# A change to a kernel

A Trainium2 kernel in Tile. Each change is traced through the code before it is run; then its result is given, and at the end why.

## The inputs

From the reference program:

~~~python
kernel_name = 'mk_flamingo_gated_d1_seqx_r4_0f3247'
~~~

The reference program's inputs, by name, type and shape:

~~~text
x: float32 [16, 112, 256]
ctx_768: float32 [16, 375, 192]
mask_BxS2_bf1: bool [16, 375]
g_xattn: float32 [1]
g_ffn: float32 [1]
L0_xattn_Wq: float32 [256, 256]
L0_xattn_Wk: float32 [192, 256]
L0_xattn_Wv: float32 [192, 256]
L0_xattn_Wo: float32 [256, 256]
L0_ffn_router_w: float32 [8, 256]
L0_ffn_gate_w: float32 [8, 256, 512]
L0_ffn_gate_b: float32 [8, 512]
L0_ffn_up_w: float32 [8, 256, 512]
L0_ffn_up_b: float32 [8, 512]
L0_ffn_down_w: float32 [8, 512, 256]
L0_ffn_down_b: float32 [8, 256]
~~~

## The kernel

This version passes the check below. Parts that the changes do not touch are left out, as marked.

~~~python
from contextlib import ExitStack
import concourse.bass as bass
import concourse.tile as tile
from concourse import mybir
from concourse.masks import make_identity
from concourse._compat import with_exitstack
F32 = mybir.dt.float32
I32 = mybir.dt.int32
AF = mybir.ActivationFunctionType
ALU = mybir.AluOpType
AX = mybir.AxisListType
PSUM = bass.MemoryType.PSUM
def merge(*lists):
    order = [
        ((i + 0.5) / len(steps), n, i) for n, steps in enumerate(lists) for i in range(len(steps))
    ]
    for _, n, i in sorted(order):
        lists[n][i]()
@with_exitstack
def kernel_body(
    ctx: ExitStack,
    tc: tile.TileContext,
# ... lines 23 to 26 left out
    g_ffn: bass.AP,
    wq: bass.AP,
    wk: bass.AP,
    wv: bass.AP,
# ... lines 31 to 39 left out
):
    nc = tc.nc
    B, N, D = x.shape
    C, M = ctxT.shape[1], ctxT.shape[2]
    H, HD = 16, 16
    E, _, F = gate_w.shape
    KD = D // 128
    CW = C - 128
    NG = H // 4
    R_MAX, R_MASK = HD, HD + 1
    KC = 125
    NKC = M // KC
    NF = F // 128
    T = B * N
    TOP = 2
    BLK = 128
    CAP = T
    NBLK = TOP * T // BLK + E - 1
    BMAX = CAP // BLK
    FIRST = B - 5
    NA = -(-(TOP * FIRST * N - E * (BLK - 1)) // BLK)
    NB = NBLK - NA
    MAIN = NB - 3
    SURE = -(-(TOP * T - E * (BLK - 1)) // BLK) - NA
    WB = 2 * F + D
    EPS = 1e-5
    BIG = 1e30
    PE, SP = mybir.EngineType.PE, mybir.EngineType.SP
    DVE, ACT = mybir.EngineType.DVE, mybir.EngineType.Activation
    POOL = mybir.EngineType.Pool
    const = ctx.enter_context(tc.tile_pool(name="const", bufs=1))
    small = ctx.enter_context(tc.tile_pool(name="small", bufs=2))
    wpool = ctx.enter_context(tc.tile_pool(name="w", bufs=1))
    dram = ctx.enter_context(tc.tile_pool(name="dram", bufs=1, space=bass.MemoryType.DRAM))
    normed = dram.tile([T, D], F32, name="normed", tag="normed")
    routed = dram.tile([E * CAP, 2], F32, name="routed", tag="routed")
    total = dram.tile([T + BLK, D], F32, name="total", tag="total")
    bias_d = dram.tile([E, WB], F32, name="bias_d", tag="bias_d")
    wg = wpool.tile([128, E, KD, F], F32, name="wg", tag="wg")
    wu = wpool.tile([128, E, KD, F], F32, name="wu", tag="wu")
    wd = wpool.tile([128, E, NF, D], F32, name="wd", tag="wd")
    def load_w(e):
        return [
            lambda: nc.scalar.dma_start(
                out=wg[:, e], in_=gate_w[e].rearrange("(k p) f -> p k f", p=128)
            ),
            lambda: nc.scalar.dma_start(
                out=wu[:, e], in_=up_w[e].rearrange("(k p) f -> p k f", p=128)
            ),
            lambda: nc.scalar.dma_start(
                out=wd[:, e], in_=down_w[e].rearrange("(k p) d -> p k d", p=128)
            ),
        ]
    ident = const.tile([128, 128], F32)
    make_identity(nc, ident)
    mhalf = const.tile([128, 1], F32)
    nc.gpsimd.memset(mhalf, -0.5)
    tiny = const.tile([128, 1], F32)
    nc.gpsimd.memset(tiny, 1e-9)
    rwT = const.tile([128, KD, E], F32)
    ones = const.tile([128, 128], F32)
    nc.gpsimd.memset(ones, 1.0)
    ahead = const.tile([N, N], F32)
    nc.gpsimd.affine_select(
        out=ahead, in_=ones[:N, :N], compare_op=ALU.is_gt, fill=0.0, base=0,
        pattern=[[1, N]], channel_multiplier=-1,
    )
    region = const.tile([128, E], F32)
    for e in range(E):
        nc.gpsimd.memset(region[:, e : e + 1], float(e * CAP))
    number_i = const.tile([N, B], I32)
    nc.gpsimd.iota(number_i, pattern=[[N, B]], base=0, channel_multiplier=1)
    number = const.tile([N, B], F32)
    nc.gpsimd.tensor_copy(number, number_i)
    lane_i = const.tile([128, 1], I32)
    nc.gpsimd.iota(lane_i, pattern=[[0, 1]], base=0, channel_multiplier=1)
    lane = const.tile([128, 1], F32)
    nc.gpsimd.tensor_copy(lane, lane_i)
    index_i = const.tile([128, NBLK], I32)
    nc.gpsimd.iota(index_i, pattern=[[1, NBLK]], base=0, channel_multiplier=0)
    index = const.tile([128, NBLK], F32)
    nc.gpsimd.tensor_copy(index, index_i)
    upto = const.tile([128, E, E], F32)
    nc.gpsimd.affine_select(
        out=upto, in_=ones[:, : E * E].rearrange("p (e i) -> p e i", i=E),
        compare_op=ALU.is_ge, fill=0.0, base=0, pattern=[[1, E], [-1, E]], channel_multiplier=0,
    )
    clear = const.tile([128, D], F32)
    nc.gpsimd.memset(clear, 0.0)
    counts = [const.tile([N, E], F32, name=f"counts{i}") for i in range(2)]
    nc.gpsimd.memset(counts[0], 0.0)
    with tc.tile_pool(name="lconst", bufs=1) as lc, tc.tile_pool(
        name="l2", bufs=2
    ) as l2, tc.tile_pool(name="pt", bufs=3) as ptp, tc.tile_pool(
        name="ps_s", bufs=2, space=PSUM
    ) as ps_s, tc.tile_pool(name="ps_m", bufs=3, space=PSUM) as ps_m, tc.tile_pool(
        name="ps_o", bufs=1, space=PSUM
    ) as ps_o, tc.manual_schedule(engines={PE, SP, DVE, ACT}), ExitStack() as room:
        ac = room.enter_context(tc.tile_pool(name="aconst", bufs=1))
        a2 = room.enter_context(tc.tile_pool(name="a2", bufs=2))
        ctx_tiles, xas, xss = {}, {}, {}
        def load_wide(tile, rows):
            nc.sync.dma_start(out=tile[:, 0, :], in_=rows[:128])
            for i in range(2):
                nc.sync.dma_start(out=tile[i * CW : (i + 1) * CW, 1, :], in_=rows[128:])
        def load_ctx(b):
            c = a2.tile([128, 2, M], F32, name=f"c_{b}", tag="c", bufs=3)
            load_wide(c, ctxT[b])
            ctx_tiles[b] = c
        def load_xa(b, q=nc.sync):
            xas[b] = a2.tile([N, D], F32, name=f"xa_{b}", tag="xa", bufs=3)
            q.dma_start(out=xas[b], in_=x[b])
        def load_xs(b):
            xss[b] = l2.tile([N, D], F32, name=f"xs_{b}", tag="xs", bufs=3)
            nc.sync.dma_start(out=xss[b], in_=x[b])
        mu = ac.tile([B, M], mybir.dt.uint8)
        nc.sync.dma_start(out=mu, in_=mask)
        load_xa(0, nc.scalar)
        load_ctx(0)
        stage_q = ac.tile([128, KD, D], F32, name="stage_q")
        nc.scalar.dma_start(out=stage_q, in_=wq.rearrange("(k p) d -> p k d", p=128))
        wk_sb = ac.tile([128, 2, D], F32)
        load_wide(wk_sb, wk)
        load_xa(1, nc.scalar)
        load_ctx(1)
        wv_sb = ac.tile([128, 2, D], F32)
        load_wide(wv_sb, wv)
        load_xa(2, nc.scalar)
        gates = const.tile([128, 2], F32)
        wo_sb = lc.tile([128, KD, D], F32)
        stage_b = ac.tile([128, 2, E * NF], F32, name="stage_b")
        def load_more():
            nc.sync.dma_start(out=gates[:, 0:1], in_=g_xattn.partition_broadcast(128))
            nc.sync.dma_start(out=gates[:, 1:2], in_=g_ffn.partition_broadcast(128))
            nc.sync.dma_start(out=wo_sb, in_=wo.rearrange("(k p) d -> p k d", p=128))
            nc.sync.dma_start(out=rwT, in_=routerT.rearrange("(k p) e -> p k e", p=128))
            nc.sync.dma_start(out=stage_b[:, 0, :], in_=gate_bT)
            nc.sync.dma_start(out=stage_b[:, 1, :], in_=up_bT)
            nc.sync.dma_start(out=bias_d[:, 2 * F :], in_=down_b)
            nc.sync.dma_start(out=total[T : T + BLK], in_=clear)
            nc.sync.dma_start(
                out=routed.rearrange("(p r) w -> p (r w)", p=128),
                in_=clear[:, : E * CAP * 2 // 128],
            )
        wqp = ac.tile([128, KD * H, 32], F32)
        nc.gpsimd.memset(wqp, 0.0)
        nc.gpsimd.tensor_copy(
            wqp[:, :, 0:HD], stage_q.rearrange("p k (h d) -> p (k h) d", d=HD)
        )
        id4 = ident.rearrange("p (r d) -> p r d", d=32)
        row_max = ac.tile([128, 1], F32)
        nc.vector.reduce_sum(row_max, id4[:, :, R_MAX], axis=AX.X)
        row_mask = ac.tile([128, 1], F32)
        nc.vector.reduce_sum(row_mask, id4[:, :, R_MASK], axis=AX.X)
        k_sb = [
            (lc if i == (B - 1) % 3 else ac).tile([128, NG, M], F32, name=f"k{i}")
            for i in range(3)
        ]
        v_sb = [
            (lc if i == (B - 1) % 2 else ac).tile([KC, NKC, H // 2, 3, HD], F32, name=f"v{i}")
            for i in range(2)
        ]
        mt = ac.tile([N, NG, 4, 32], F32)
        def set_keys(i):
            nc.scalar.copy(
                k_sb[i].rearrange("p g m -> p (g m)"), row_max.to_broadcast([128, NG * M])
            )
        set_keys(0)
        scrap = lc.tile([1, 1], F32)
        iota_e = lc.tile([N, E], F32)
        valid = ac.tile([B, 1], F32)
        nc.vector.reduce_max(valid, mu, axis=AX.X)
        valid_b = ac.tile([B, 128], F32)
        nc.vector.tensor_copy(valid_b, valid.to_broadcast([B, 128]))
        low = ac.tile([B, 1], F32)
        nc.vector.tensor_scalar(low, valid, BIG, None, ALU.mult)
        vps = ps_m.tile([128, 512], F32, name="vps", tag="m")
        nc.tensor.transpose(vps[:, :B], valid_b, ident[:B, :B])
        q_scale = ac.tile([128, B], F32)
        mb = ac.tile([B, M], F32)
        tg = const.tile([128, 2], F32)
        def bias_rows():
            for i in range(2):
                bps = ps_m.tile([128, 512], F32, name=f"bps{i}", tag="m")
                nc.tensor.transpose(bps[: E * NF, :128], stage_b[:, i, :], ident)
                bsb = small.tile([E * NF, 128], F32, name=f"bsb{i}", tag=f"bsb{i}", bufs=1)
                nc.scalar.copy(bsb, bps[: E * NF, :128])
                nc.sync.dma_start(
                    out=bias_d[:, i * F : (i + 1) * F].rearrange("e (k p) -> e k p", p=128),
                    in_=bsb,
                )
        st = [{} for _ in range(B)]
        pairs = [{} for _ in range(B // 2)]
        def apart(ins, b, what):
            if b >= FIRST:
                tc.declare_no_dep(ins.ins, group=what + "_first", reason="rows of others")
                tc.add_to_no_dep_group(what + "_late", ins.ins)
        def first(ins, j, what):
            if j < NA:
                tc.declare_no_dep(ins.ins, group=what + "_late", reason="rows of others")
                tc.add_to_no_dep_group(what + "_first", ins.ins)
        def ln_stats(s, src):
            stats = small.tile([N, nc.vector.BN_STATS_DIM], F32, name="stats", tag="stats")
            nc.vector.bn_stats(stats, src)
            s["mv"] = small.tile([N, nc.vector.BN_AGGR_DIM], F32, name="mv", tag="mv", bufs=4)
            nc.vector.bn_aggr(s["mv"], stats)
            ve = small.tile([N, 1], F32, name="ve", tag="ve")
            nc.vector.tensor_scalar_add(ve, s["mv"][:, 1:2], EPS)
            s["rstd"] = small.tile([N, 1], F32, name="rstd", tag="rstd", bufs=4)
            nc.gpsimd.tensor_tensor(s["rstd"], ve, mhalf[:N], ALU.pow)
        def ln_apply(s, src, dst):
            nc.vector.tensor_scalar(
                dst, src, s["mv"][:, 0:1], s["rstd"], ALU.subtract, ALU.mult
            )
        def norm_a(b):
            ln_stats(st[b], xas[b])
        def norm_b(b):
            st[b]["xn"] = a2.tile([N, D], F32, name=f"xn_{b}", tag="xn")
            ln_apply(st[b], xas[b], st[b]["xn"])
        def turn_x(b):
            pr = pairs[b // 2]
            if b % 2 == 0:
                pr["xnT"] = a2.tile([128, KD, 2, N], F32, name=f"xnT_{b}", tag="xnT")
            ps = ps_m.tile([128, 512], F32, name=f"xt_{b}", tag="m")
            for k in range(KD):
                nc.tensor.transpose(
                    ps[:, k * N : (k + 1) * N],
                    st[b]["xn"][:, k * 128 : (k + 1) * 128],
                    ident[:N, :N],
                )
            nc.scalar.activation(
                pr["xnT"][:, :, b % 2, :],
                ps[:, : KD * N].rearrange("p (k n) -> p k n", n=N),
                AF.Copy,
                scale=q_scale[:, b : b + 1],
            )
        def queries(b):
            pr, u = pairs[b // 2], b % 2
            if u == 0:
                pr["q1"] = a2.tile([128, NG, 2 * N], F32, name=f"q1_{b}", tag="q1")
            ps = ps_m.tile([128, 512], F32, name=f"q_{b}", tag="m")
            for j in range(2):
                g = 2 * u + j
                for k in range(KD):
                    nc.tensor.matmul(
                        ps[:, j * 2 * N : (j + 1) * 2 * N],
                        lhsT=wqp[:, k * H + 4 * g : k * H + 4 * g + 4, :],
                        rhs=pr["xnT"][:, k],
                        start=(k == 0),
                        stop=(k == KD - 1),
                    )
            nc.vector.tensor_scalar(
                pr["q1"][:, 2 * u : 2 * u + 2, :],
                ps[:, : 4 * N].rearrange("p (j n) -> p j n", j=2),
                row_mask,
                None,
                ALU.add,
            )
        def masks(b):
            for r in range(4):
                row = 32 * r + R_MASK
                nc.sync.dma_start(
                    out=k_sb[b % 3][row : row + 1],
                    in_=mb[b : b + 1].unsqueeze(1).to_broadcast([1, NG, M]),
                )
        def keys(b, j):
            c = ctx_tiles[b]
            if j == 0:
                st[b]["kc"] = a2.tile([128, 2, M], F32, name=f"kc_{b}", tag="kc", bufs=1)
            ps = st[b]["kp", j] = ps_m.tile([128, 512], F32, name=f"kp_{b}_{j}", tag="m")
            nc.tensor.matmul(
                ps[:, :M], lhsT=wk_sb[:, 0, j * 128 : (j + 1) * 128], rhs=c[:, 0, :],
                start=True, stop=False,
            )
        def keys_end(b):
            c = ctx_tiles[b]
            for j in range(2):
                rows = slice(j * CW, (j + 1) * CW)
                nc.tensor.matmul(
                    st[b]["kp", j][:, :M],
                    lhsT=wk_sb[rows, 1, j * 128 : (j + 1) * 128],
                    rhs=c[rows, 1, :],
                    start=False, stop=True,
                )
            for j in range(2):
                keys_out(b, j)
        def keys_out(b, j):
            ps = st[b]["kp", j]
            nc.scalar.copy(st[b]["kc"][:, j, :], ps[:, :M])
            if j == 1:
                kt, kc = k_sb[b % 3], st[b]["kc"]
                for r in range(4):
                    for gh in range(2):
                        q = nc.scalar if b == 0 and gh else nc.sync
                        q.dma_start(
                            out=kt[32 * r : 32 * r + HD, gh : NG : 2, :],
                            in_=kc[64 * gh + 16 * r : 64 * gh + 16 * r + HD],
                        )
        def values(b, chunks):
            ct = ctx_tiles[b]
            pss = []
            for c in chunks:
                ps = ps_m.tile([128, 512], F32, name=f"vp_{b}_{c}", tag="m")
                pss.append(ps)
                nc.tensor.matmul(
                    ps[:KC, :D], lhsT=ct[:, 0, c * KC : (c + 1) * KC], rhs=wv_sb[:, 0, :],
                    start=True, stop=False,
                )
            for i, (c, ps) in enumerate(zip(chunks, pss)):
                rows = slice(i * CW, (i + 1) * CW)
                nc.tensor.matmul(
                    ps[:KC, :D],
                    lhsT=ct[rows, 1, c * KC : (c + 1) * KC],
# ... lines 353 to 355 left out
            for c, ps in zip(chunks, pss):
                nc.scalar.copy(
                    v_sb[b % 2][:, c, :, 0:3:2, :],
                    ps[:KC, :D].rearrange("p (h t d) -> p h t d", t=2, d=HD),
                )
        def maxima(b, u):
            g, rp = divmod(u, 2)
            q1, kt = pairs[b // 2]["q1"], k_sb[b % 3]
            ps = ps_s.tile([128, 2, 512], F32, name=f"s_{b}_{u}", tag="s")
            def head(j):
                rows = slice(32 * (2 * rp + j), 32 * (2 * rp + j) + 32)
                nc.tensor.matmul(
                    ps[:N, j, :M],
                    lhsT=q1[rows, g, (b % 2) * N : (b % 2 + 1) * N],
                    rhs=kt[rows, g, :],
                    start=True,
                    stop=True,
                )
            def empty():
                nc.vector.reduce_max(
                    mt[:, g, 2 * rp : 2 * rp + 2, R_MAX], ps[:N, :, :M], axis=AX.X
                )
            return [lambda j=j: head(j) for j in range(2)], empty
        def q_less_max(b):
            ps = ps_m.tile([128, 512], F32, name=f"mt_{b}", tag="m")
            for g in range(NG):
                nc.tensor.transpose(
                    ps[:, g * N : (g + 1) * N],
                    mt[:, g].rearrange("p r d -> p (r d)"),
                    ident[:N, :N],
                )
            st[b]["q2"] = l2.tile([128, NG, N], F32, name=f"q2_{b}", tag="q2")
            nc.vector.tensor_tensor(
                st[b]["q2"],
                pairs[b // 2]["q1"][:, :, (b % 2) * N : (b % 2 + 1) * N],
                ps[:, : NG * N].rearrange("p (g n) -> p g n", n=N),
                ALU.subtract,
            )
        def scores(b, u):
            c, rp = divmod(u, 2)
            q2, kt = st[b]["q2"], k_sb[b % 3]
            ps = ps_s.tile([128, 2, 512], F32, name=f"st_{b}_{u}", tag="s")
            def group(g):
                for j in range(2):
                    rows = slice(32 * (2 * rp + j), 32 * (2 * rp + j) + 32)
                    nc.tensor.matmul(
                        ps[:KC, j, g * N : (g + 1) * N],
                        lhsT=kt[rows, g, c * KC : (c + 1) * KC],
                        rhs=q2[rows, g, :],
                        start=True,
                        stop=True,
                    )
            def empty():
                pt = st[b][u] = ptp.tile([KC, 2, NG * N], F32, name=f"pt_{b}_{u}", tag="pt")
                nc.scalar.activation(pt, ps[:KC, :, : NG * N], AF.Exp)
            return [lambda g=g: group(g) for g in range(NG)], empty
        def both(i, first, second):
            units = [
                what(i + shift, u) for what, shift, u in (first, second) if 0 <= i + shift < B
            ]
            merge(*(steps for steps, _ in units))
            for _, empty in units:
                empty()
        def weighted(b, c):
            if c == 0:
                st[b]["o"] = ps_o.tile([128, 512], F32, name=f"o_{b}", tag="o")
            o, vt = st[b]["o"], v_sb[b % 2]
            for g in range(NG):
                for r in range(4):
                    rp, j = divmod(r, 2)
                    nc.tensor.matmul(
                        o[32 * r : 32 * r + 32, g * N : (g + 1) * N],
                        lhsT=vt[:, c, 2 * g + rp, j : j + 2, :].rearrange("p t d -> p (t d)"),
                        rhs=st[b][2 * c + rp][:, j, g * N : (g + 1) * N],
                        start=(c == 0 and g == 0),
                        stop=(c == NKC - 1),
                        skip_group_check=True,
                    )
            if c == NKC - 1:
                st[b]["osb"] = l2.tile([128, NG * N], F32, name=f"osb_{b}", tag="osb", bufs=1)
                nc.scalar.copy(st[b]["osb"], o[:, : NG * N])
        def turn_o(b):
            s = st[b]
            ps = ps_m.tile([128, 512], F32, name=f"ot_{b}", tag="m")
            for g in range(NG):
                nc.tensor.transpose(
                    ps[:N, g * 128 : (g + 1) * 128], s["osb"][:, g * N : (g + 1) * N], ident
                )
            o4 = ps[:N, :].rearrange("p (h t d) -> p h t d", t=4, d=HD)
            rd = small.tile([N, H // 2, 2], F32, name="rd", tag="rd")
            nc.vector.reciprocal(rd, o4[:, :, 1:3, 0])
            s["on"] = l2.tile([N, H // 2, 2, HD], F32, name=f"on_{b}", tag="on", bufs=1)
            nc.vector.tensor_tensor(
                s["on"],
                o4[:, :, 0:4:3, :],
                rd.unsqueeze(3).to_broadcast([N, H // 2, 2, HD]),
                ALU.mult,
            )
        def turn_on(b):
            s = st[b]
            ps = ps_m.tile([128, 512], F32, name=f"ont_{b}", tag="m")
            on = s["on"].rearrange("p h t d -> p (h t d)")
            for k in range(KD):
                nc.tensor.transpose(
                    ps[:, k * N : (k + 1) * N], on[:, k * 128 : (k + 1) * 128], ident[:N, :N]
                )
            s["onT"] = l2.tile([128, KD * N], F32, name=f"onT_{b}", tag="onT", bufs=1)
            nc.scalar.copy(s["onT"], ps[:, : KD * N])
        def project(b):
            s, xb = st[b], xss[b]
            ps = ps_m.tile([128, 512], F32, name=f"pr_{b}", tag="m")
            for k in range(KD):
                nc.tensor.matmul(
                    ps[:N, :D],
                    lhsT=s["onT"][:, k * N : (k + 1) * N],
                    rhs=wo_sb[:, k, :],
                    start=(k == 0),
                    stop=(k == KD - 1),
                )
            nc.vector.scalar_tensor_tensor(
                xb, ps[:N, :D], tg[:N, 0:1], xb, ALU.mult, ALU.add
            )
            nc.sync.dma_start(out=total[b * N : (b + 1) * N], in_=xb)
            ln_stats(s, xb)
        def norm2(b):
            s = st[b]
            s["row"] = l2.tile([N, D], F32, name=f"row_{b}", tag="row")
            ln_apply(s, xss[b], s["row"])
            nc.sync.dma_start(out=normed[b * N : (b + 1) * N], in_=s["row"])
            s["ent"] = small.tile([N, TOP, 2], F32, name=f"ent_{b}", tag="ent", bufs=3)
            nc.gpsimd.tensor_copy(
                s["ent"][:, :, 0], number[:, b : b + 1].to_broadcast([N, TOP])
            )
        def turn_x2(b):
            s = st[b]
            ps = ps_m.tile([128, 512], F32, name=f"x2t_{b}", tag="m")
            for k in range(KD):
                nc.tensor.transpose(
                    ps[:, k * N : (k + 1) * N],
                    s["row"][:, k * 128 : (k + 1) * 128],
                    ident[:N, :N],
                )
            s["x2"] = l2.tile([128, KD * N], F32, name=f"x2_{b}", tag="x2", bufs=1)
            nc.scalar.copy(s["x2"], ps[:, : KD * N])
        def logits(b):
            s = st[b]
            lp = ps_m.tile([128, 512], F32, name=f"lg_{b}", tag="m")
            for k in range(KD):
                nc.tensor.matmul(
                    lp[:N, :E], lhsT=s["x2"][:, k * N : (k + 1) * N], rhs=rwT[:, k, :],
                    start=(k == 0), stop=(k == KD - 1),
                )
            mx = small.tile([N, 1], F32, name="mx", tag="mx")
            nc.vector.reduce_max(mx, lp[:N, :E], axis=AX.X)
            ex = small.tile([N, E], F32, name="ex", tag="ex")
            nc.vector.tensor_scalar(ex, lp[:N, :E], mx, None, ALU.subtract)
            s["exp_in"] = ex
        def logits_exp(b):
            s = st[b]
            s["ex"] = small.tile([N, E], F32, name="exx", tag="exx")
            nc.scalar.activation(s["ex"], s["exp_in"], AF.Exp)
        def choose(b):
            s = st[b]
            sm = small.tile([N, 1], F32, name="sm", tag="sm")
            nc.vector.reduce_sum(sm, s["ex"], axis=AX.X)
            nc.vector.reciprocal(sm, sm)
            pr = small.tile([N, E], F32, name="pr", tag="pr")
            nc.vector.tensor_scalar(pr, s["ex"], sm, None, ALU.mult)
            top = small.tile([N, 8], F32, name="top", tag="top")
            nc.vector.max(top, pr)
            which = small.tile([N, 8], mybir.dt.uint32, name="which", tag="which")
            nc.vector.max_index(which, top, pr)
            tot = small.tile([N, 1], F32, name="tot", tag="tot")
            nc.vector.scalar_tensor_tensor(
                tot, top[:, 0:1], top[:, 1:2], tiny[:N], ALU.add, ALU.add
            )
            nc.vector.reciprocal(tot, tot)
# ... lines 533 to 535 left out
            own = small.tile([N, TOP], F32, name="own", tag="own")
            nc.vector.tensor_copy(own, which[:, 0:TOP])
            s["ch"] = small.tile([N, TOP, E], F32, name="ch", tag="ch")
            nc.vector.tensor_tensor(
                s["ch"],
                iota_e.unsqueeze(1).to_broadcast([N, TOP, E]),
                own.unsqueeze(2).to_broadcast([N, TOP, E]),
                ALU.is_equal,
            )
            s["sel"] = small.tile([N, E], F32, name="sel", tag="sel")
            nc.vector.tensor_tensor(s["sel"], s["ch"][:, 0], s["ch"][:, 1], ALU.add)
        def place(b):
            s = st[b]
            pos = ps_m.tile([128, 512], F32, name=f"pos_{b}", tag="m")
            nc.tensor.matmul(pos[:N, :E], lhsT=ahead, rhs=s["sel"], start=True, stop=False)
            nc.tensor.matmul(
                pos[:N, :E], lhsT=ones[:N, :N], rhs=counts[b % 2], start=False, stop=True
            )
            nc.vector.tensor_tensor(counts[(b + 1) % 2], counts[b % 2], s["sel"], ALU.add)
            at = small.tile([N, E], F32, name="at", tag="at")
            nc.vector.tensor_tensor(at, pos[:N, :E], region[:N], ALU.add)
            both = small.tile([N, TOP, E], F32, name="both", tag="both")
            nc.vector.tensor_tensor(
                both, s["ch"], at.unsqueeze(1).to_broadcast([N, TOP, E]), ALU.mult
            )
            picked = small.tile([N, TOP], F32, name="picked", tag="picked")
            nc.vector.reduce_sum(picked, both, axis=AX.X)
            slot = small.tile([N, TOP], I32, name="slot", tag="slot")
            nc.vector.tensor_copy(slot, picked)
            for k in range(TOP):
                if b >= FIRST:
                    nc.gpsimd.memset(scrap, 0.0)
                ins = nc.gpsimd.indirect_dma_start(
                    out=routed,
                    out_offset=bass.IndirectOffsetOnAxis(slot[:, k : k + 1], 0),
                    in_=s["ent"][:, k, :],
                    in_offset=None,
                )
                tc.declare_no_dep(
# ... lines 575 to 581 left out
        def fetch(i):
            if 0 <= i + 2 < B and i + 2 > 1:
                load_ctx(i + 2)
            if 0 < i + 1 < B:
                masks(i + 1)
            if 2 < i + 6 < B:
                load_xa(i + 6)
            if 0 <= i - 1 < B:
                load_xs(i - 1)
            if i >= 1:
                for _ in range(2):
                    if bulk:
                        bulk.pop(0)()
        def tm(t, m):
            return both, (scores, -1, t), (maxima, 0, m)
        order = [
            (keys, 1, 0), (q_less_max, -1), (keys, 1, 1), (choose, -4), (queries, 2),
            (norm_a, 5), (keys_end, 1),
            tm(0, 1), (turn_o, -2), (turn_x2, -3), (turn_x, 4),
            tm(1, 0), (turn_on, -2), (place, -4), (norm_b, 5), (values, 0, (0, 1)),
            tm(2, 3), (weighted, -1, 0), (logits, -3), (logits_exp, -3),
            tm(3, 2), (project, -2),
            tm(4, 5), (weighted, -1, 1), (norm2, -2),
            tm(5, 4), (values, 0, (2,)),
            (both, (maxima, 0, 6), (maxima, 0, 7)), (weighted, -1, 2),
        ]
        norm_a(0)
        nc.vector.tensor_scalar_mul(q_scale, vps[:, :B], HD**-0.5)
        norm_a(1)
        norm_b(0)
        norm_b(1)
        nc.vector.tensor_scalar(mb, mu, 1.0, low, ALU.subtract, ALU.mult)
        masks(0)
        for b in range(3, 5):
            load_xa(b)
        turn_x(0)
        turn_x(1)
        keys(0, 0)
        keys(0, 1)
        keys_end(0)
        norm_a(2)
        norm_b(2)
        norm_a(3)
        nc.gpsimd.memset(mt, 0.0)
        norm_b(3)
        for i in range(2):
            nc.gpsimd.memset(v_sb[i], 1.0)
        nc.gpsimd.tensor_copy(iota_e, index[:N, :E])
        load_xa(5)
        set_keys(1)
        queries(0)
        queries(1)
        fetch(0)
        keys(1, 0)
        keys(1, 1)
        keys_end(1)
        set_keys(2)
        load_more()
        first_order = [
            (both, (maxima, 0, 0), (maxima, 0, 1)), (values, 0, (0, 1)), (norm_a, 4),
            (both, (maxima, 0, 2), (maxima, 0, 3)), (turn_x, 2),
            (both, (maxima, 0, 4), (maxima, 0, 5)), (turn_x, 3), (values, 0, (2,)), (norm_b, 4),
            (both, (maxima, 0, 6), (maxima, 0, 7)), (queries, 2), (turn_x, 4), (norm_a, 5),
            (norm_b, 5),
        ]
        plan = {}
        def row_counts():
            ps = ps_m.tile([128, 512], F32, name="cps", tag="m")
            nc.tensor.matmul(
                ps[:, :E], lhsT=ones[:N, :], rhs=counts[plan["n"] % 2], start=True, stop=True
            )
            return ps[:, :E]
        def sums_of(rows, factor, out, name):
            sums = lc.tile([128, E, E], F32, name=name)
            nc.vector.scalar_tensor_tensor(
                sums, upto, factor, rows.unsqueeze(1).to_broadcast([128, E, E]),
                ALU.mult, ALU.mult,
            )
            nc.vector.reduce_sum(out, sums, axis=AX.X)
        def whole_blocks(nb, count, most, name):
            more = lc.tile([128, E, most], F32, name=name)
            full = [128, E, most]
            nc.vector.scalar_tensor_tensor(
                more,
                index[:, 1 : most + 1].unsqueeze(1).to_broadcast(full),
                float(BLK),
                count.unsqueeze(2).to_broadcast(full),
                ALU.mult,
                ALU.is_le,
            )
            nc.vector.reduce_sum(nb, more, axis=AX.X)
        first_a = lc.tile([128, NA], I32)
        expert_a = lc.tile([128, NA], I32)
        base_a = lc.tile([128, E], F32)
        taken = lc.tile([128, E], F32)
        behind = lc.tile([128, E], F32)
        nb_a = lc.tile([128, E], F32)
        end_a = lc.tile([128, E], F32)
        begin_a = lc.tile([128, E], F32)
        past_a = lc.tile([128, NA, E], F32)
        own_a = lc.tile([128, NA, E], F32)
        at_a = lc.tile([128, NA], F32)
        def plan_first():
            full = [128, NA, E]
            pa = {}
            def rows():
                plan["n"] = FIRST
                pa["count"] = row_counts()
            return [
# ... lines 691 to 694 left out
                lambda: nc.vector.tensor_tensor(
                    past_a,
                    end_a.unsqueeze(1).to_broadcast(full),
                    index[:, :NA].unsqueeze(2).to_broadcast(full),
                    ALU.is_le,
                ),
                lambda: nc.vector.reduce_sum(at_a, past_a, axis=AX.X),
                lambda: nc.vector.tensor_scalar(expert_a, at_a, float(E - 1), None, ALU.min),
                lambda: nc.vector.scalar_tensor_tensor(
                    base_a, begin_a, -float(BLK), region, ALU.mult, ALU.add
                ),
                lambda: nc.vector.tensor_scalar(
                    own_a[:, :, 0:1], past_a[:, :, 0:1], -1.0, 1.0, ALU.mult, ALU.add
                ),
                lambda: nc.vector.tensor_tensor(
                    own_a[:, :, 1:E], past_a[:, :, 0 : E - 1], past_a[:, :, 1:E], ALU.subtract
                ),
                lambda: nc.vector.tensor_tensor(
                    own_a, own_a, base_a.unsqueeze(1).to_broadcast(full), ALU.mult
                ),
                lambda: nc.vector.reduce_sum(at_a, own_a, axis=AX.X),
                lambda: nc.vector.scalar_tensor_tensor(
                    first_a, index[:, :NA], float(BLK), at_a, ALU.mult, ALU.add
                ),
            ]
        def plan_taken():
            nc.vector.tensor_scalar(behind, begin_a, float(NA), None, ALU.min)
            nc.vector.scalar_tensor_tensor(
                taken, end_a, float(NA), behind, ALU.min, ALU.subtract
            )
            nc.vector.scalar_tensor_tensor(
                behind, taken, float(BLK), region, ALU.mult, ALU.add
            )
        bs = [{} for _ in range(NBLK)]
        ents = lc.tile([BLK, NBLK, 2], F32, name="ents")
        toks = lc.tile([BLK, NBLK], I32, name="toks")
        LEAD = 4
        columns = {"a": (first_a, expert_a)}
        def of_block(j):
            return ("a", j) if j < NA else ("b", j - NA)
        def load_list(j):
            which, n = of_block(j)
            at = nc.values_load(
                columns[which][0][0:1, n : n + 1],
                engines=[SP], min_val=0, max_val=E * CAP - BLK,
            )
            first(
                nc.sync.dma_start(out=ents[:, j, :], in_=routed[bass.ds(at, BLK), :]), j, "lists"
            )
        def tokens(j, n):
            nc.vector.tensor_copy(toks[:, j : j + n], ents[:, j : j + n, 0])
        def gather(j):
            bs[j]["x"] = ptp.tile([BLK, D], F32, name=f"x_{j}", tag="x", bufs=LEAD + 1)
            nc.gpsimd.indirect_dma_start(
                out=bs[j]["x"],
                out_offset=None,
                in_=normed[: FIRST * N] if j < NA else normed,
                in_offset=bass.IndirectOffsetOnAxis(toks[:, j : j + 1], 0),
            )
        plan_steps = []
        for i in range(B):
# ... lines 756 to 762 left out
            if i == B - 1:
                for j in range(NA):
                    load_list(j)
            for what, *args in order if i else first_order:
                if what is both:
                    both(i, *args)
                elif 0 <= i + args[0] < B:
                    what(i + args[0], *args[1:])
                if what is place and i + args[0] == FIRST - 1:
                    plan_steps = plan_first()
                    plan_steps.pop(0)()
                elif what is both:
                    for step in plan_steps[:4]:
                        step()
                    plan_steps = plan_steps[4:]
                    groups += 1
                    if i == B - 1 and groups == 5:
                        tokens(0, NA)
                        for j in range(LEAD):
                            gather(j)
        q_less_max(B - 1)
        room.close()
        rp = room.enter_context(tc.tile_pool(name="rows", bufs=3))
        hp = room.enter_context(tc.tile_pool(name="h", bufs=2))
        room.enter_context(tc.manual_schedule(engines={POOL}))
        def load_bias(j):
            which, n = of_block(j)
            ex = nc.values_load(
                columns[which][1][0:1, n : n + 1], engines=[SP], min_val=0, max_val=E - 1
            )
            bs[j]["b"] = rp.tile([BLK, WB], F32, name=f"b_{j}", tag="b", bufs=4)
            nc.sync.dma_start(
                out=bs[j]["b"],
                in_=bias_d[bass.ds(ex, 1)].partition_broadcast(BLK).rearrange("p o w -> p (o w)"),
            )
        pp = room.enter_context(tc.tile_pool(name="plan", bufs=1))
        E2 = 2 * E
        def column(name, n=1, d=None, dtype=F32):
            return pp.tile([128, n] if d is None else [128, n, d], dtype, name=name)
# ... lines 802 to 809 left out
        where, at, left, expert, here, aside = (
            column(n, NB) for n in ("where", "at", "left", "expert", "here", "aside")
        )
# ... lines 813 to 815 left out
        tos = pp.tile([BLK, MAIN - SURE], I32, name="tos")
        aimed = column("aimed", MAIN - SURE)
        V = nc.vector
        def by_column(t):
            return t.unsqueeze(1).to_broadcast([128, NB, E2])
        def by_part(t):
            return t.unsqueeze(2).to_broadcast([128, NB, E2])
        def plan_lanes():
            V.tensor_scalar(spare, lane, float(T), None, ALU.add)
            V.tensor_scalar(spare_n, spare, -1.0, None, ALU.mult)
            V.tensor_scalar(sizes[:, E:], region, 0.0, float(BLK), ALU.mult, ALU.add)
        def plan_rest():
            def rows():
                plan["n"] = B
                V.tensor_copy(count, row_counts())
            def experts():
                parts = [128, NB, 2, E]
                V.tensor_tensor(
                    work.rearrange("p n (h e) -> p n h e", e=E),
                    own.rearrange("p n (h e) -> p n h e", e=E),
                    index[:, :E].unsqueeze(1).unsqueeze(1).to_broadcast(parts),
                    ALU.mult,
                )
            return [
# ... lines 840 to 842 left out
                lambda: V.scalar_tensor_tensor(
                    rest, whole_n, -float(BLK), count, ALU.mult, ALU.add
                ),
                lambda: V.tensor_scalar(sized[:, :E], rest, 0.0, None, ALU.is_gt),
                lambda: sums_of(sized[:, :E], 1.0, ends[:, :E], "sums_r"),
                lambda: sums_of(sized[:, E:], 1.0, ends[:, E:], "sums_w"),
                lambda: V.tensor_scalar(
                    ends[:, E:], ends[:, E:], ends[:, E - 1 : E], None, ALU.add
                ),
                lambda: V.tensor_tensor(begins, ends, sized, ALU.subtract),
                lambda: V.tensor_scalar(over, ends[:, E2 - 1 :], -float(MAIN), None, ALU.add),
                lambda: V.tensor_scalar(back, over, 0.0, None, ALU.min),
                lambda: V.tensor_scalar(where, index[:, :NB], back, None, ALU.add),
# ... lines 856 to 880 left out
        def targets(j, n):
            tokens(j, n)
            n = min(n, NA + MAIN - SURE - j)
            if n > 0:
                m = slice(j - NA, j - NA + n)
                V.tensor_tensor(aimed[:, m], ents[:, j : j + n, 0], here[:, m], ALU.mult)
                V.tensor_tensor(tos[:, m], aimed[:, m], aside[:, m], ALU.add)
        def turn(j):
            s = bs[j]
            ps = ps_m.tile([128, 512], F32, name=f"bx_{j}", tag="m")
            for k in range(KD):
                nc.tensor.transpose(
                    ps[:, k * BLK : (k + 1) * BLK], s["x"][:, k * 128 : (k + 1) * 128], ident
                )
            s["xT"] = rp.tile([128, KD, BLK], F32, name=f"xT_{j}", tag="xT")
            nc.scalar.copy(s["xT"].rearrange("p k n -> p (k n)"), ps[:, : KD * BLK])
        def gate(j):
            s = bs[j]
            which, n = of_block(j)
            s["e"] = nc.values_load(
                columns[which][1][0:1, n : n + 1], engines=[PE], min_val=0, max_val=E - 1
            )
            s["ps"] = ps_s.tile([128, 2, 512], F32, name=f"gu_{j}", tag="s")
            product(j, 0, wg)
        def product(j, i, w):
            s = bs[j]
            for k in range(KD):
                nc.tensor.matmul(
                    s["ps"][:, i, :F],
                    lhsT=s["xT"][:, k, :],
                    rhs=w[:, bass.ds(s["e"], 1), k, :].rearrange("p o f -> p (o f)"),
                    start=(k == 0),
                    stop=(k == KD - 1),
                )
        def up(j):
            product(j, 1, wu)
            gated(j)
            upped(j)
        def with_bias(j, i):
            s = bs[j]
            nc.vector.tensor_tensor(
                s["gu"][:, i], s["ps"][:, i, :F], s["b"][:, i * F : (i + 1) * F], ALU.add
            )
        def gated(j):
            s = bs[j]
            s["gu"] = hp.tile([BLK, 2, F], F32, name=f"gu_{j}", tag="gu")
            with_bias(j, 0)
            s["sg"] = hp.tile([BLK, F], F32, name=f"sg_{j}", tag="sg")
            nc.scalar.activation(s["sg"], s["gu"][:, 0], AF.Tanh, scale=0.5)
        def upped(j):
            s = bs[j]
            with_bias(j, 1)
            gu, sg = s["gu"], s["sg"]
            nc.vector.scalar_tensor_tensor(sg, sg, 1.0, gu[:, 0], ALU.add, ALU.mult)
            s["h"] = hp.tile([BLK, F], F32, name=f"h_{j}", tag="h")
            nc.vector.tensor_tensor(s["h"], sg, gu[:, 1], ALU.mult)
            s["pb"] = hp.tile([BLK, D], F32, name=f"pb_{j}", tag="pb", bufs=3)
            nc.scalar.activation(
                s["pb"], s["b"][:, 2 * F :], AF.Copy, scale=ents[:, j, 1:2]
            )
        def turn_h(j):
            s = bs[j]
            ps = ps_m.tile([128, 512], F32, name=f"ht_{j}", tag="m")
            for f in range(NF):
                nc.tensor.transpose(
                    ps[:, f * BLK : (f + 1) * BLK], s["h"][:, f * 128 : (f + 1) * 128], ident
                )
            s["hT"] = hp.tile([128, NF, BLK], F32, name=f"hT_{j}", tag="hT")
            nc.scalar.activation(
                s["hT"].rearrange("p k n -> p (k n)"), ps[:, : NF * BLK], AF.Copy, scale=0.5
            )
        def down(j):
            s = bs[j]
            pd = ps_m.tile([128, 512], F32, name=f"pd_{j}", tag="m")
# ... lines 955 to 962 left out
            y = hp.tile([BLK, D], F32, name=f"y_{j}", tag="y", bufs=4)
# ... lines 964 to 984 left out
        FULL, LAST = NA + MAIN - SURE, NA + MAIN
# ... lines 986 to 1001 left out
            def begin(j=j):
                gate(j)
                turn(j + 1)
            pieces += [begin, lambda j=j: up(j), lambda j=j: others(j)]
        def ending():
            j = LAST - 1
            gate(j)
            gated(j)
            down(j - 2)
            turn_h(j - 1)
            product(j, 1, wu)
            upped(j)
            down(j - 1)
            turn_h(j)
            down(j)
        pieces.append(ending)
        def blocks(n):
            for _ in range(n):
                pieces.pop(0)()
        def exps(u):
            for step in (unit := scores(B - 1, u))[0]:
                step()
            unit[1]()
# ... lines 1025 to 1111 left out
def kernel(**inputs):
# ... lines 1113 to 1115 left out
    def bias_rows(a):
        e, f = a.shape
        return a.reshape(e * f // 128, 128).T
# ... lines 1119 to 1139 left out
    for name, v in given.items():
        v = np.ascontiguousarray(v)
        arrays[f"in_{name}_dram"] = v
        args.append(
            nc.dram_tensor(
# ... lines 1145 to 1147 left out
    args.append(nc.dram_tensor("out_dram", a["x"].shape, F32, kind="ExternalOutput").ap())
# ... lines 1149 to 1153 left out
~~~

## The check

Each version is built for the chip and then run in the instruction-level simulator with its race detector on. The run must end, and the outputs must be finite and agree with the reference within bounds. A version can fail by a data race, a semaphore race, a deadlock, NaN or inf, wrong values, a read of memory that it has not written, or a refusal by the build. The simulator fills memory that was never written with NaN and refuses most reads of bytes that still belong to an earlier tile. Tile gives a tile its slot at its first write; tiles of one tag take their slots in the order in which the code first writes them, while other ready work may be reordered; a deadlock over slots is found when the kernel is built.

## Change 1, to the kernel above

~~~diff
--- before.py
+++ after.py
@@ -595,14 +595,14 @@
         def tm(t, m):
             return both, (scores, -1, t), (maxima, 0, m)
         order = [
-            (keys, 1, 0), (q_less_max, -1), (keys, 1, 1), (choose, -4), (queries, 2),
+            (queries, 2), (keys, 1, 0), (q_less_max, -1), (keys, 1, 1), (choose, -4),
             (norm_a, 5), (keys_end, 1),
-            tm(0, 1), (turn_o, -2), (turn_x2, -3), (turn_x, 4),
-            tm(1, 0), (turn_on, -2), (place, -4), (norm_b, 5), (values, 0, (0, 1)),
+            tm(0, 1), (turn_o, -2), (values, 0, (2,)),
+            tm(1, 0), (turn_x2, -3), (turn_on, -2), (place, -4), (turn_x, 4), (norm_b, 5),
             tm(2, 3), (weighted, -1, 0), (logits, -3), (logits_exp, -3),
             tm(3, 2), (project, -2),
             tm(4, 5), (weighted, -1, 1), (norm2, -2),
-            tm(5, 4), (values, 0, (2,)),
+            tm(5, 4), (values, 0, (0, 1)),
             (both, (maxima, 0, 6), (maxima, 0, 7)), (weighted, -1, 2),
         ]
         norm_a(0)
~~~

### Trace

1. The diff has one hunk, inside `order`, used for every `i >= 1` (`order if i else first_order`).
   - `(queries, 2)` moves from after `choose` to the very front. It touches a PSUM tile of tag "m", `xnT` and tag "q1".
   - `(turn_x2, -3)` and `(turn_x, 4)` move from after `turn_o` to after `tm(1, 0)`. They touch tags "m", "x2" and "xnT".
   - `(values, 0, (2,))` moves up to after `turn_o`, and `(values, 0, (0, 1))` moves down to after `tm(5, 4)`. They touch tag "m" and `v_sb[i % 2]`.

2. Inputs of the moved `queries`. `queries(b)` reads `pr["xnT"][:, k]`, both halves of the pair, so an even b needs turn_x(b) and turn_x(b+1). At trip i, b = i+2, and turn_x(i+3) ran in trip i-1. At i=1, queries(3) needs turn_x(2) and turn_x(3), both in `first_order`. At i=2, queries(4) needs turn_x(4) from `first_order` and turn_x(5) from trip 1. The data is there.

3. Output slot of the moved `queries`. An even b runs `pr["q1"] = a2.tile([128, NG, 2 * N], F32, name=f"q1_{b}", tag="q1")`. No `bufs` is given, so the pool's `tc.tile_pool(name="a2", bufs=2)` rules: two slots. The first write is `nc.vector.tensor_scalar(pr["q1"][...], ...)`, on DVE.

   Readers of a pair's q1 are `maxima(b, u)` on PE (trip b) and `q_less_max(b)`, which reads `pairs[b // 2]["q1"]` in `nc.vector.tensor_tensor(st[b]["q2"], ...)` on DVE, in trip b+1. For pair (0, 1) the last reader is q_less_max(1), in trip 2.

   By hand:
   - Before the loop: queries(0) takes slot 0 for q1_0; queries(1) writes its other half.
   - i=0: `first_order` has `(queries, 2)`, so queries(2) takes slot 1 for q1_2.
   - i=1, new order: queries(3) has u=1 and fills q1_2; then q_less_max(0) reads q1_0.
   - i=2, new order: queries(4) has u=0 and needs a slot for q1_4. q1_0 still awaits q_less_max(1), now the third entry of the same trip. q1_2 still awaits maxima(2), later in trip 2.

   Both slots are held by tiles whose remaining readers stand after the request.

4. Can something let q_less_max(1) run first? The whole loop is inside `tc.manual_schedule(engines={PE, SP, DVE, ACT})`, so PE and DVE take their code order. On DVE the tensor_scalar into q1_4 stands before the tensor_tensor of q_less_max(1). The tensor_scalar waits for the release of q1_0, and that release waits for the tensor_tensor behind it in the same in-order stream. The cycle is closed. Nothing on Pool takes part, so its freedom to reorder gives no way out.

   Under the old order, `(q_less_max, -1)` preceded `(queries, 2)`: at i=2 q_less_max(1) released q1_0, then q1_4 took its slot. Two slots were exactly enough only with that order.

5. Is trip 2 reached with b=4 in range? The guard is `0 <= i + args[0] < B`. `FIRST = B - 5` and `place` reaching FIRST-1 require B of at least 6, so queries(4) exists. Even a larger B only repeats the pattern at every even i.

6. PSUM tag "m", `bufs=3`. At the head of a trip queries now takes one bank and its DVE evacuation is near. Then keys(…,0), the transpose of q_less_max and keys(…,1) hold three at most, one emptied by DVE. That is lighter than before, when queries took a bank while both kp tiles were open.

7. The values move. `values(i, (2,))` writes `v_sb[i % 2][:, 2]`, last read by weighted(i-2, 2) at the end of trip i-1, which comes earlier. weighted(i, 0) reads chunks 0 and 1 from trip i+1, after their new place in trip i. Each call uses its own "m" tiles (one, then two). `ctx_tiles[i]` stays live to the later call: load_ctx(i+3) in trip i+1 comes after it. No fault here; `v_sb[b % 2][:, c, ...]` is printed.

8. turn_x and turn_x2. turn_x(i+4) for even i needs an xnT slot whose old pair was last read by queries(i+1) in trip i-1. turn_x2(i-3) reads "row" from norm2 in trip i-1, and logits(i-3) comes after it in `tm(2, 3)`'s wake. Both keep order.

9. Weighing. The single fault is the q1 slot cycle at trip 2, on DVE's fixed order, certain on any schedule that honours `manual_schedule`. It concerns waiting and not stale data, since the slot is not granted while q1_0 has a reader left. The forecast is a deadlock over slots, found when the kernel is built.

Verdict before the run: it deadlocks (chance of passing: 3 in 100).

### Result

The version deadlocked.

~~~text
DeadlockException: Deadlock detected!
Tile ent_3_1731 (needed by I-1732, InstTensorCopy from kernel.py::486) is waiting for a slot of tag 'ent' of pool 'small' (bufs=3); all of that tag's slots are held by ent_0_850, ent_1_1125, ent_2_1429.
Tile q1_4_662 (needed by I-668, InstTensorScalarPtr from kernel.py::291) is waiting for a slot of tag 'q1' of pool 'a2' (bufs=2); all of that tag's slots are held by q1_0_280, q1_2_406.
Tile kp_3_1_679 (needed by I-680, InstMatmult from kernel.py::310) is waiting for a slot of tag 'm' of pool 'ps_m' (bufs=3); all of that tag's slots are held by kp_3_0_670, mt_1_672, q_4_663.
If the tiles on a line above must be live at the same time, raise bufs= for their tag or give some of them another tag.
  line 1149, in kernel: with tile.TileContext(nc) as tc:
~~~

## Trying a fix

Steps 3 and 4 found this: `q1_4` (I-668) waits on both q1 slots, held by `q1_0` and `q1_2`. The lines for `kp_3_1` and `ent_3` follow from that stall. A repair must place `q_less_max(1)` before `queries(4)`; moving it first needs no extra SBUF.

~~~diff
--- before.py
+++ after.py
@@ -596,5 +596,5 @@
             return both, (scores, -1, t), (maxima, 0, m)
         order = [
-            (queries, 2), (keys, 1, 0), (q_less_max, -1), (keys, 1, 1), (choose, -4),
+            (q_less_max, -1), (queries, 2), (keys, 1, 0), (keys, 1, 1), (choose, -4),
             (norm_a, 5), (keys_end, 1),
             tm(0, 1), (turn_o, -2), (values, 0, (2,)),
~~~

At trip 2 `q_less_max(1)` performs the last read of `q1_0` before `q1_4` asks for its slot, and `queries` still precedes both `keys` calls and `choose`. The reads of `mt` follow the maxima of the previous trip. DVE empties the `mt` and `q` banks, leaving room for both `kp` tiles within three. The moved values and transposes keep their orders of reading; left-out lines are the remaining risk. Chance of passing: 92 in 100.

The patched version passed the check.

The run confirms the reordering for the check; on a chip it was not run. The patch cures the fault, and `queries` still precedes both `keys` calls. It gives up the very front place of `queries`, and it no longer leaves `queries` and `keys(…, 0)` as PE work between the last `maxima` and the transposes that read `mt`. "A repair must place" is false: `bufs=3` on "q1" would also break the cycle, if SBUF has room.

## Why change 1 failed

The check's description gives the rule: a tile gets its slot at its first write. Under `manual_schedule` that write, if its engine is a listed one, keeps its place in the code order of its engine, so the reader that frees a slot must not stand behind the write that waits for it on that engine. With two slots for "q1", the earlier order was protected by `(q_less_max, -1)` standing before `(queries, 2)`.

On a chip. The build stops while the instructions are being ordered, so no program exists and nothing reaches a chip.

The trace in hindsight. The trace's forecast was right, and by the right cause. Steps 3 and 4 decided it, and the run of the changed version bears them out.

Step 6 is false in "That is lighter than before". Four "m" tiles are requested over three slots in both orders: `q_4`, `kp_3_0`, `mt_1`, `kp_3_1` after the change, and `kp_3_0`, `mt_1`, `kp_3_1`, `q_4` before it. Each peaks at three, with one DVE release needed before the fourth.

The result settles that trip 2 is reached. The patched version keeps the moved `values`, `turn_x` and `turn_x2` entries and passes, which supports the conclusions of steps 7 and 8. Step 7 is inexact in "weighted(i, 0) reads chunks 0 and 1": `weighted(b, c)` reads only chunk `c`, so chunk 1 is read by `weighted(i, 1)`. Both calls stand in trip i+1, so its conclusion holds. No deciding step rested on left-out lines.

To carry over. When a step that first writes a pool tile is moved earlier in a software-pipelined order under `manual_schedule`, count the tag's live tiles at the new place. If they hold every slot, check that the remaining accesses of at least one of them can finish without that write: none may stand behind it in the fixed order of its engine, or wait, on any engine, for work that does.
